# A change to a kernel

A Trainium2 kernel in Tile. Each change is traced through the code before it is run; then its result is given, and at the end why.

## The inputs

The reference program's inputs, by name, type and shape:

~~~text
L0_attn_a_x: float32 [4, 256, 256]
L0_attn_a_W_in: float32 [9248, 256]
L0_attn_a_conv_w: float32 [512, 1, 4]
L0_attn_a_conv_b: float32 [512]
L0_attn_a_A_log: float32 [32]
L0_attn_a_D_param: float32 [512]
L0_attn_a_dt_bias: float32 [32]
L0_attn_a_W_out: float32 [256, 512]
L0_attn_b_Wq: float32 [2048, 256]
L0_attn_b_Wk: float32 [2048, 256]
L0_attn_b_Wv: float32 [4096, 256]
L0_attn_b_Wo: float32 [256, 4096]
L0_attn_b_Wq_conv: float32 [2048, 128, 4]
L0_attn_b_bq_conv: float32 [2048]
L0_attn_b_Wk_conv: float32 [2048, 128, 4]
L0_attn_b_bk_conv: float32 [2048]
L0_attn_b_Wg: float32 [16, 256]
L0_attn_b_bg: float32 [16]
L0_attn_b_Wb: float32 [16, 256]
L0_attn_b_bb: float32 [16]
L0_ffn_gate_w: float32 [16, 256]
L0_ffn_sgate_w: float32 [1, 256]
L0_ffn_w13: float32 [16, 352, 256]
L0_ffn_w2: float32 [16, 256, 176]
L0_ffn_shared_gate_up_w: float32 [1408, 256]
L0_ffn_shared_down_w: float32 [256, 704]
~~~

## The kernel

This version passes the check below. Parts that the changes do not touch are left out, as marked.

~~~python
from contextlib import ExitStack
import concourse.bass as bass
import concourse.tile as tile
from concourse import mybir
from concourse._compat import with_exitstack
from concourse.ap import dram_disjoint_views
from concourse.masks import make_identity
F32 = mybir.dt.float32
FR = mybir.dt.float32r
BF = mybir.dt.bfloat16
I32 = mybir.dt.int32
AF = mybir.ActivationFunctionType
ALU = mybir.AluOpType
AX = mybir.AxisListType
P = 128
NB, SEQ, DM = 4, 256, 256
T = NB * SEQ
NT = T // P
KC = DM // P
MH, MHD, DI = 32, 16, 512
AH, VE = 16, 256
NE, TOPK, EI, SI = 16, 4, 176, 704
EH = EI // 2
NSH = (SI + P - 1) // P
SREST = SI % P
NSLOT = T * TOPK // P + NE - 1
SURE = T * TOPK // P + 4
NS2 = NSLOT + NSLOT % 2
MASKED = -1.0e30
@with_exitstack
def stack_kernel(
    ctx: ExitStack,
# ... lines 33 to 42 left out
    m_wout,
    a_wqk,
    a_wconv,
    a_bconv,
    a_wv,
# ... lines 48 to 55 left out
):
    nc = tc.nc
    const = ctx.enter_context(tc.tile_pool(name="const", bufs=1))
    resid = ctx.enter_context(tc.tile_pool(name="resid", bufs=1))
    small = ctx.enter_context(tc.tile_pool(name="small", bufs=1))
    wpool = ctx.enter_context(tc.tile_pool(name="wpool", bufs=3))
    dram = ctx.enter_context(tc.tile_pool(name="dram", bufs=1, space=bass.MemoryType.DRAM))
    psw = ctx.enter_context(tc.tile_pool(name="psw", bufs=4, space=bass.MemoryType.PSUM))
    psacc = ctx.enter_context(tc.tile_pool(name="psacc", bufs=1, space=bass.MemoryType.PSUM))
    def first(fn):
        def run(*args):
            with tc.high_priority(400):
                return fn(*args)
        return run
    def bank(name):
        return psw.tile([P, 512], F32, tag="bank", name=name)
    def acc_bank(j, name):
        return psacc.tile([P, 512], F32, tag=f"acc{j}", name=f"{name}_{j}")
    x = resid.tile([P, NT, DM], F32, tag="x", name="x")
    x_rows = x_in.rearrange("(t p) d -> p t d", p=P)
    for i in range(0, NT, 2):
        nc.sync.dma_start(x[:, i : i + 2, :], x_rows[:, i : i + 2, :])
    ident = const.tile([P, P], F32, tag="ident", name="ident")
    make_identity(nc, ident)
    upto = const.tile([P, P], F32, tag="upto", name="upto")
    nc.gpsimd.memset(upto, 1.0)
    nc.gpsimd.affine_select(
        out=upto, in_=upto, compare_op=ALU.is_ge, fill=0.0, base=0, pattern=[[1, P]], channel_multiplier=-1
    )
    after = const.tile([P, P], F32, tag="after", name="after")
    nc.gpsimd.memset(after, 1.0)
    nc.gpsimd.affine_select(
        out=after, in_=after, compare_op=ALU.is_gt, fill=0.0, base=0, pattern=[[-1, P]], channel_multiplier=1
    )
    fpool = rpool = None
    before = const.tile([P, P], BF, tag="before", name="before")
    nc.gpsimd.memset(before, 1.0)
    nc.gpsimd.affine_select(
        out=before, in_=before, compare_op=ALU.is_gt, fill=0.0, base=0, pattern=[[1, P]], channel_multiplier=-1
    )
    ones = const.tile([P, P], BF, tag="ones", name="ones")
    nc.gpsimd.memset(ones, 1.0)
    def counted(name, n, step, base, lane_step):
        ci = small.tile([P, n], I32, tag="counted", name=f"{name}_i", bufs=1)
        nc.gpsimd.iota(ci, pattern=[[step, n]], base=base, channel_multiplier=lane_step)
        c = const.tile([P, n], F32, tag=name, name=name)
        nc.vector.tensor_copy(c, ci)
        return c
# ... lines 104 to 106 left out
    convw = const.tile([P, DI // P, 4], F32, tag="convw", name="convw")
    nc.gpsimd.dma_start(convw, m_convw)
    convb = const.tile([P, DI // P], F32, tag="convb", name="convb")
    nc.gpsimd.dma_start(convb, m_convb)
    dpar = const.tile([P, DI // P], F32, tag="dpar", name="dpar")
    nc.gpsimd.dma_start(dpar, m_d)
    dtb = const.tile([P, MH], F32, tag="dtb", name="dtb")
    nc.gpsimd.dma_start(dtb, m_dtb.partition_broadcast(P))
    alog = const.tile([P, MH], F32, tag="alog", name="alog")
    nc.gpsimd.dma_start(alog, m_alog.partition_broadcast(P))
    bbg = const.tile([P, 2 * AH], F32, tag="bbg", name="bbg")
    nc.gpsimd.dma_start(bbg, a_bbg.partition_broadcast(P))
    bconv = const.tile([P, 2, AH], F32, tag="bconv", name="bconv")
    nc.gpsimd.dma_start(bconv, a_bconv)
    def halves(hi, lo, src, hi_eng, lo_eng):
        (hi_eng.copy if hi_eng is nc.scalar else hi_eng.tensor_copy)(hi, src)
        lo_eng.tensor_sub(lo, src, hi)
    def pair(pool, shape, tag, name, bufs=None):
        kw = {} if bufs is None else {"bufs": bufs}
        return (
            pool.tile(shape, FR, tag=f"{tag}_h", name=f"{name}_h", **kw),
            pool.tile(shape, FR, tag=f"{tag}_l", name=f"{name}_l", **kw),
        )
    def load_split(shape, src, tag, name, hi_eng, lo_eng, bufs=3, sbufs=2, pool=wpool):
        st = pool.tile(shape, F32, tag=f"{tag}_s", name=f"{name}_s", bufs=sbufs)
        nc.sync.dma_start(st, src)
        w = pair(pool, shape, tag, name, bufs)
        halves(w[0], w[1], st, hi_eng, lo_eng)
        return w
    def mm3(ps, a, b, start, stop, **kw):
        nc.tensor.matmul(ps, a[0], b[0], start=start, stop=False, **kw)
        nc.tensor.matmul(ps, a[0], b[1], start=False, stop=False, **kw)
        nc.tensor.matmul(ps, a[1], b[0], start=False, stop=stop, **kw)
    def at(w, *idx):
        return (w[0][idx], w[1][idx])
    def small_w(src, n, name):
        return load_split([P, KC, n], src, f"sw{n}", name, nc.scalar, nc.vector, bufs=1, sbufs=1)
    class Normed:
        def __init__(self, tag, rows=None):
            self.tag, self.rows, self.T, self.tok = tag, rows, [None, None], [None] * NT
            self.mv = small.tile([P, NT, 2], F32, tag="ln_mv", name=f"mv_{tag}", bufs=2)
            self.rstd = small.tile([P, NT], F32, tag="ln_rstd", name=f"rstd_{tag}", bufs=2)
        @first
        def stats(self, half):
            tag, mv = self.tag, self.mv
            H = NT // 2
            s = slice(half * H, (half + 1) * H)
            for i in range(half * H, (half + 1) * H):
                st = small.tile([P, 6], F32, tag="ln_st", name=f"st_{tag}_{i}", bufs=3)
                nc.vector.bn_stats(st, x[:, i, :])
                nc.vector.bn_aggr(mv[:, i, :], st)
            ve = small.tile([P, H], F32, tag="ln_ve", name=f"ve_{tag}_{half}", bufs=2)
            nc.vector.tensor_scalar_add(ve, mv[:, s, 1], 1e-5)
            sd = small.tile([P, H], F32, tag="ln_sd", name=f"sd_{tag}_{half}", bufs=2)
            nc.scalar.activation(sd, ve, AF.Sqrt)
            r0 = small.tile([P, H], F32, tag="ln_r0", name=f"r0_{tag}_{half}", bufs=2)
            nc.vector.reciprocal(r0, sd)
            t = small.tile([P, H], F32, tag="ln_t", name=f"t_{tag}_{half}", bufs=2)
# ... lines 165 to 168 left out
            for i in range(half * H, (half + 1) * H):
                xn = small.tile([P, DM], F32, tag="xn", name=f"xn_{tag}_{i}", bufs=NT)
# ... lines 171 to 177 left out
        def turn(self, half):
            H = NT // 2
            xT = pair(resid, [P, KC, 512], f"xT{half}", f"xT_{self.tag}_{half}")
            for k in range(KC):
                pt = bank(f"pt_{self.tag}_{half}_{k}")
                for j in range(H):
                    nc.tensor.transpose(pt[:, bass.ts(j, P)], self.tok[half * H + j][:, k * P : (k + 1) * P], ident)
                halves(xT[0][:, k], xT[1][:, k], pt, nc.scalar, nc.vector)
            self.T[half] = xT
    def tokens_first(v, zT, first_row, n):
        rows = slice(first_row, first_row + n)
        for i in range(v.shape[1]):
            nc.tensor.transpose(v[:, i, :], zT[rows, bass.ts(i, P)], ident[rows, rows])
    def feature_proj(ps, xn, w, half):
        for k in range(KC):
            mm3(ps, w(k), at(xn.T[half], slice(None), k), k == 0, k == KC - 1)
    def narrow_proj(v, xn, w, n, half, name):
        ps = bank(name)
        feature_proj(ps, xn, lambda k: at(w, slice(None), k), half)
        zT = small.tile([n, 512], F32, tag="zT", name=f"{name}_s", bufs=1)
        nc.scalar.copy(zT, ps[:n, :])
        tokens_first(v[:, half * (NT // 2) : (half + 1) * (NT // 2), :], zT, 0, n)
    def log1p_exp_neg_abs(z, n, tag):
        def t(what):
            return small.tile([P, NT, n], F32, tag=f"l1p_{what}_{n}", name=f"{what}_{tag}")
        y, u, w, e = t("y"), t("u"), t("w"), t("e")
        nc.vector.scalar_tensor_tensor(y, z, -1.0, z, ALU.mult, ALU.min)
        nc.scalar.activation(y, y, AF.Exp)
        nc.vector.tensor_scalar_add(u, y, 1.0)
# ... lines 207 to 213 left out
        nc.vector.tensor_mul(u, u, y)
        return u
    @first
    def tile_sums(g, nh, tag):
        res = []
        for what, tri in (("cum", upto), ("rest", after)):
            ps = bank(f"ps_{what}_{tag}")[:, : NT * nh].rearrange("p (t h) -> p t h", h=nh)
            nc.tensor.matmul(ps, tri, g, start=True, stop=True)
            s = small.tile([P, NT * MH], F32, tag=what, name=f"{what}_{tag}")
            s = s[:, : NT * nh].rearrange("p (t h) -> p t h", h=nh)
            nc.vector.tensor_copy(s, ps)
            res.append(s)
        return res
    @first
    def rows_to_dram(src, nh, dst, tag):
        flat = src.rearrange("p t h -> p (t h)")
        per = P // nh
        for g in range(NT * nh // P):
            ps = bank(f"ps_rt_{tag}_{g}")
            nc.tensor.transpose(ps[:, :P], flat[:, g * P : (g + 1) * P], ident)
            s = small.tile([P, P], F32, tag="rt", name=f"rt_{tag}_{g}", bufs=2)
            nc.vector.tensor_copy(s, ps[:, :P])
            for j in range(per):
                nc.sync.dma_start(dst[:, g * per + j, :], s[j * nh : (j + 1) * nh, :])
    def decays(dec, rows_d, cum, rest, h):
        rv = rows_d[h : h + 1].rearrange("h (b t) l -> h b t l", t=2)
        nc.sync.dma_start(dec[:, :, 0:2, :], rv.to_broadcast([P, NB, 2, P]))
        nc.sync.dma_start(dec[:, :, 2, :], rv[:, :, 1, :].to_broadcast([P, NB, P]))
        def cols(c, t):
            return c.rearrange("p (b t) h -> p b t h", t=2)[:, :, t, h : h + 1].to_broadcast([P, NB, P])
        for k, op, c, t in ((0, nc.vector.tensor_sub, cum, 0), (1, nc.vector.tensor_add, rest, 0), (2, nc.vector.tensor_sub, cum, 1)):
            op(dec[:, :, k, :], dec[:, :, k, :], cols(c, t))
        for k in (0, 2):
            diag = dec[:, :, k, :]
            nc.gpsimd.affine_select(
                out=diag,
                in_=diag,
                compare_op=ALU.is_ge,
                fill=MASKED,
                base=0,
                pattern=[[0, NB], [1, P]],
                channel_multiplier=-1,
            )
        nc.scalar.activation(dec, dec, AF.Exp)
    def scores(sc, dec, kT, qT, tag):
        for b in range(NB):
            ps = bank(f"sc_{tag}_{b}")
            first, second = bass.ds(b * SEQ, P), bass.ds(b * SEQ + P, P)
            nc.tensor.matmul(ps[:, :SEQ], kT[:, first], qT[:, bass.ts(b, SEQ)], start=True, stop=True)
            nc.tensor.matmul(ps[:, SEQ : SEQ + P], kT[:, second], qT[:, second], start=True, stop=True)
            nc.vector.tensor_mul(
                sc[:, b], ps[:, : SEQ + P].rearrange("p (k l) -> p k l", l=P), dec[:, b]
            )
    def add_transposed(acc, half, pool, tag):
        o = pool.tile([P, KC, 512], F32, tag="oT", name=f"oT_{tag}_{half}", bufs=1)
        for k in range(KC):
            (nc.scalar.copy if k else nc.vector.tensor_copy)(o[:, k], acc[k])
        for i2 in range(2):
            ps = bank(f"pt_{tag}_{half}_{i2}")
            i0 = half * 4 + i2 * 2
            for j in range(2):
                for k in range(KC):
                    nc.tensor.transpose(
                        ps[:, j * DM + k * P : j * DM + (k + 1) * P], o[:, k, bass.ts(2 * i2 + j, P)], ident
                    )
            nc.vector.tensor_add(x[:, i0 : i0 + 2, :], x[:, i0 : i0 + 2, :], ps.rearrange("p (t d) -> p t d", d=DM))
    def mixer_a(xn, nxt):
        NC4 = DI // P
        with ExitStack() as lctx:
            big = lctx.enter_context(tc.tile_pool(name="a_big", bufs=1))
            pro = tc.tile_pool(name="a_pro", bufs=2)
            work = pro.__enter__()
            valT = [big.tile([P, T], F32, tag=f"valT{c}", name=f"valT{c}") for c in range(NC4)]
            val = [big.tile([P, NT, 4, 48], F32, tag=f"val{c}", name=f"val{c}") for c in range(NC4)]
            gateT = [big.tile([P, T], F32, tag=f"gateT{c}", name=f"gateT{c}") for c in range(NC4)]
            for c in range(NC4):
                nc.gpsimd.memset(val[c][:, :, :, MHD : 2 * MHD], 0.0)
            wvg, vps = [None] * NC4, [None] * NC4
            def val_gate(c, half):
                if half == 0:
                    wvg[c] = load_split([P, 2, KC, P], m_wvg[c], "w512", f"wvg_{c}", nc.scalar, nc.vector)
                    vps[c] = work.tile([P, NB, SEQ + 3], F32, tag="vp", name=f"vp_{c}")
                    nc.gpsimd.memset(vps[c][:, :, 0:3], 0.0)
                w, vp = wvg[c], vps[c]
                ps = bank(f"ps_val_{c}_{half}")
                feature_proj(ps, xn, lambda k: at(w, slice(None), 0, k), half)
                nc.scalar.copy(vp[:, 2 * half : 2 * half + 2, 3:], ps.rearrange("p (b l) -> p b l", l=SEQ))
                ps = bank(f"ps_gate_{c}_{half}")
                feature_proj(ps, xn, lambda k: at(w, slice(None), 1, k), half)
                nc.scalar.activation(gateT[c][:, bass.ts(half, 512)], ps, AF.Silu)
            def convolve(c):
                vp = vps[c]
                acc = valT[c].rearrange("p (b l) -> p b l", l=SEQ)
                nc.vector.tensor_scalar(
                    acc, vp[:, :, 0:SEQ], convw[:, c, 0:1], convb[:, c : c + 1], ALU.mult, ALU.add
                )
                for j in range(1, 4):
                    nc.vector.scalar_tensor_tensor(
                        acc, vp[:, :, j : j + SEQ], convw[:, c, j : j + 1], acc, ALU.mult, ALU.add
                    )
                nc.scalar.activation(acc, acc, AF.Silu)
            def turn_values(c):
                for half in range(2):
                    pt = bank(f"pt_val_{c}_{half}")
                    for j in range(4):
                        nc.tensor.transpose(pt[:, bass.ts(j, P)], valT[c][:, bass.ts(4 * half + j, P)], ident)
                    pv = pt.rearrange("p (t g e d) -> p t g e d", t=4, e=2, d=MHD)
                    for e in range(2):
                        nc.vector.tensor_copy(
                            val[c][:, 4 * half : 4 * half + 4, :, 32 * e : 32 * e + MHD], pv[:, :, :, e, :]
                        )
            wdt = small_w(m_wdt, P, "wdt")
            zdt = acc_bank(0, "z_dt")[:, : NT * MH].rearrange("p (t n) -> p t n", n=MH)
            @first
            def log_decays():
                z = small.tile([P, NT, MH], F32, tag="z_dt", name="z_dt")
                nc.vector.tensor_add(z, zdt, dtb.unsqueeze(1).to_broadcast([P, NT, MH]))
                l1p = log1p_exp_neg_abs(z, MH, "dt")
                nc.vector.scalar_tensor_tensor(z, z, 0.0, l1p, ALU.max, ALU.add)
                ea = small.tile([P, MH], F32, tag="ea", name="ea")
                nc.scalar.activation(ea, alog, AF.Exp)
                nc.vector.scalar_tensor_tensor(
                    z, z, -1.0, ea.unsqueeze(1).to_broadcast([P, NT, MH]), ALU.mult, ALU.mult
                )
                return z
            xn.stats(0)
            xn.turn(0)
            xn.stats(1)
            val_gate(0, 0)
# ... lines 343 to 354 left out
            cum_d = dram.tile([MH, NT, P], F32, tag="cum_a", name="cum_a")
# ... lines 356 to 363 left out
            work = lctx.enter_context(tc.tile_pool(name="a_work", bufs=2))
            def project(h):
                w = load_split([P, 2, KC, P], m_wbc[h], "w512", f"wbc_{h}", nc.scalar, nc.vector)
                dec = work.tile([P, NB, 3, P], F32, tag="dec", name=f"dec_{h}", bufs=5)
                decays(dec, cum_d, cum, rest, h)
                bc = []
                for s in range(2):
                    t = work.tile([P, T], F32, tag=f"bc{s}", name=f"bc{s}_{h}")
# ... lines 372 to 376 left out
                return h, dec, bc
            def score(h, dec, bc):
                scores(dec, dec, bc[0], bc[1], f"a{h}")
                return h, dec
# ... lines 381 to 397 left out
            def drain(pend):
                nonlocal group, yps
                group.append(score(*pend))
                if len(group) == 4:
# ... lines 402 to 406 left out
                    if p == 1:
                        for half in range(2):
                            cols = bass.ts(half, 512)
                            y = gateT[c][:, cols]
                            tmp = work.tile([P, 512], F32, tag="ytmp", name=f"ytmp_{c}_{half}", bufs=1)
# ... lines 412 to 453 left out
    def route(tag, lg):
        nk = NT * TOPK
        H = NT // 2
        r = {}
        def t(name, shape, dtype=F32):
            return rpool.tile(shape, dtype, tag=name, name=f"{name}_{tag}")
# ... lines 460 to 487 left out
        def ranks():
            ps = acc_bank(1, f"ps_rank_{tag}")
            pre = ps[:, : NT * NE].rearrange("p (t e) -> p t e", e=NE)
            tot = ps[:, NT * NE : NT * NE + NE]
            nc.tensor.matmul(pre, before, mb, start=True, stop=False, skip_group_check=True)
            for j in range(1, NT):
                nc.tensor.matmul(
                    pre[:, j:, :], ones, mb[:, : NT - j, :], start=False, stop=j == NT - 1, skip_group_check=True
                )
            for i in range(NT):
                nc.tensor.matmul(tot, ones, mb[:, i, :], start=False, stop=i == NT - 1, skip_group_check=True)
            r["pre"], r["tot"] = pre, tot
        @first
        def numbered():
            a, b = cnt
            nc.vector.tensor_single_scalar(a[:, :, NE:], rep[:, :, :NE], 0.0, ALU.is_lt)
            m = t("mask", [P, NT, NE])
            nc.vector.tensor_copy(m, a[:, :, NE:])
            for sh in (1, 2, 4, 8):
                nc.vector.tensor_add(b[:, :, NE:], a[:, :, NE:], a[:, :, NE - sh : 2 * NE - sh])
                a, b = b, a
            nc.vector.tensor_mul(m, m, a[:, :, NE:])
            r["cnt"] = m
# ... lines 511 to 548 left out
        def inverse(q):
            oh = rpool.tile([P, NT, P], FR, tag="oh", name=f"oh_{tag}_{q}", bufs=2)
            js = bass.ts(q, NT)
            def spread(what, n):
                return what[:, js].unsqueeze(2).to_broadcast([P, NT, n])
# ... lines 554 to 556 left out
            os = rpool.tile([P, NT, NS2], FR, tag="os", name=f"os_{tag}_{q}", bufs=2)
# ... lines 558 to 563 left out
        def inverse_sum(q):
            if q == 0:
                r["tab"] = acc_bank(2, f"ps_tab_{tag}")[:, :NS2]
            oh, os = r["inv", q]
            for j in range(NT):
                nc.tensor.matmul(
                    r["tab"], oh[:, j], os[:, j], start=q + j == 0, stop=q == TOPK - 1 and j == NT - 1
                )
        @first
        def inverse_table():
            tab = r["tab"]
            ti = fpool.tile([P, NS2], I32, tag="ti", name=f"ti_{tag}")
            nc.vector.tensor_single_scalar(ti, tab, -1.0, ALU.add)
            gi = fpool.tile([P, NS2], I32, tag="gi", name=f"gi_{tag}")
            nc.vector.tensor_single_scalar(gi, ti, T - 1, ALU.bitwise_and)
            wi = fpool.tile([P, NS2], I32, tag="wi", name=f"wi_{tag}")
            nc.vector.tensor_single_scalar(wi, ti, 2 * TOPK * T - 1, ALU.bitwise_and)
            r["gather"], r["scatter"] = gi, wi
        def owners():
# ... lines 583 to 591 left out
            ei = fpool.tile([1, NSLOT], I32, tag="ei", name=f"ei_{tag}")
            nc.vector.tensor_single_scalar(ei, ef, float(NE - 1), ALU.min)
            used = fpool.tile([1, 1], I32, tag="used", name=f"used_{tag}")
            nc.vector.tensor_copy(used, r["end"][0:1, NE - 1 : NE])
            r["owner"], r["used"] = ei, used
        def picked():
            pick = t("pick", [P, TOPK, NT, NE])
            for k in range(TOPK):
                nc.vector.scalar_tensor_tensor(
                    pick[:, k], r["cnt"], float(k + 1), wts[:, :, :NE], ALU.is_equal, ALU.mult
                )
            ck = fpool.tile([P, TOPK, NT], F32, tag="ck", name=f"ck_{tag}")
            nc.vector.tensor_reduce(ck, pick, AX.X, ALU.add)
            r["ck"] = ck
        return r, weights, ranks, numbered, bases, inverse, inverse_sum, inverse_table, owners, picked
    def ffn(tag, xn, nxt):
        nonlocal fpool, rpool
        with ExitStack() as fctx:
            fpool = fctx.enter_context(tc.tile_pool(name=f"f_{tag}", bufs=1))
            w13 = fpool.tile([P, NE, KC, 2 * EI], F32, tag="w13", name=f"w13_{tag}")
            w2e = fpool.tile([EH, NE, 2, DM], F32, tag="w2e", name=f"w2e_{tag}")
            sdn = fpool.tile([P, NSH, DM], F32, tag="sdn", name=f"sdn_{tag}")
            hT = [fpool.tile([P, T], F32, tag=f"hT{c}", name=f"hT_{tag}_{c}") for c in range(NSH)]
            sg = fpool.tile([P, NT], F32, tag="sg", name=f"sg_{tag}")
            with ExitStack() as lctx:
                rpool = lctx.enter_context(tc.tile_pool(name=f"r_{tag}", bufs=1))
                lg = acc_bank(0, f"ps_router_{tag}")[:, : NT * (NE + 1)].rearrange("p (t n) -> p t n", n=NE + 1)
                r, weights, ranks, numbered, bases, inverse, inverse_sum, inverse_table, owners, picked = route(tag, lg)
                wsh = [None] * NSH
                def fetch(c):
                    wsh[c] = load_split([P, 2, KC, P], f_sgu[c], "w512", f"sgu_{tag}_{c}", nc.scalar, nc.gpsimd)
                def up(c, half):
                    w = wsh[c]
                    pg, pu = bank(f"pg_{tag}_{c}_{half}"), bank(f"pu_{tag}_{c}_{half}")
                    feature_proj(pg, xn, lambda k: at(w, slice(None), 0, k), half)
                    feature_proj(pu, xn, lambda k: at(w, slice(None), 1, k), half)
                    if c == 0:
                        route_rows(half, pg)
                    nr = SREST if c == 0 else P
                    s = rpool.tile([P, 512], F32, tag="silu", name=f"silu_{tag}_{c}_{half}", bufs=2)
                    nc.scalar.activation(s[:nr], pg[:nr], AF.Silu)
                    nc.vector.tensor_mul(hT[c][:nr, bass.ts(half, 512)], s[:nr], pu[:nr])
                @first
                def route_rows(half, pg):
                    rows = slice(SREST, SREST + NE + 1)
                    lT = rpool.tile([P, 512], F32, tag="lT", name=f"lT_{tag}_{half}", bufs=1)
                    nc.scalar.copy(lT[rows], pg[rows])
                    tokens_first(lg[:, half * (NT // 2) : (half + 1) * (NT // 2), :], lT, SREST, NE + 1)
# ... lines 640 to 678 left out
            with ExitStack() as lctx:
                work = lctx.enter_context(tc.tile_pool(name=f"s_{tag}", bufs=3))
                yk = nc.dram_tensor(f"yk_{tag}", [TOPK * T, DM], F32, kind="Internal").ap()
                yks = dram_disjoint_views(yk, NSLOT)
                def ring(n, shape, name, pool=work, dtype=F32):
                    return [pool.tile(shape, dtype, tag=f"{name}{i}", name=f"{name}{i}_{tag}", bufs=1) for i in range(n)]
                AHEAD = 6
# ... lines 686 to 695 left out
                def gather(s):
                    xg = xgs[s % AHEAD]
                    nc.gpsimd.indirect_dma_start(
                        out=xg,
                        out_offset=None,
                        in_=xn.rows[:, :],
                        in_offset=bass.IndirectOffsetOnAxis(ap=r["gather"][:, s : s + 1], axis=0),
                        bounds_check=T - 1,
                        oob_is_err=False,
                    )
                def turn(s):
                    ps, xg, xs = px[s % 2], xgs[s % AHEAD], xss[s % 3]
                    for k in range(KC):
                        nc.tensor.transpose(ps[:, bass.ts(k, P)], xg[:, bass.ts(k, P)], ident)
                    halves(xs[0], xs[1], ps[:, :DM].rearrange("p (k t) -> p k t", t=P), nc.scalar, nc.vector)
                def expert(s):
                    e = nc.values_load(
                        r["owner"][0:1, s : s + 1],
                        engines=[mybir.EngineType.PE, mybir.EngineType.Activation, mybir.EngineType.DVE],
                        min_val=0,
                        max_val=NE - 1,
                        skip_runtime_bounds_check_because="counts at most 16 experts, and takes the least of that and 15",
                    )
                    st["e", s] = e
                    halves(wss[s % 2][0], wss[s % 2][1], w13[:, e], nc.scalar, nc.vector)
                def gate_up(s):
                    gu, xs, g, h = pgu[s % 2][:, : 2 * EI], xss[s % 3], gs[s % 2], hs[s % 2]
                    for k in range(KC):
                        mm3(gu, at(xs, slice(None), k), at(wss[s % 2], slice(None), k), k == 0, k == KC - 1)
                    nc.scalar.activation(g, gu[:, :EI], AF.Silu)
                    nc.vector.tensor_mul(h, g, gu[:, EI:])
                def turn_back(s):
                    ps, h, ht = ph[s % 2], hs[s % 2], hss[s % 3]
                    for j in range(2):
                        nc.tensor.transpose(ps[:EH, bass.ts(j, P)], h[:, bass.ts(j, EH)], ident)
                    nc.vector.tensor_copy(ht, ps[:EH, :DM].rearrange("p (j t) -> p j t", t=P))
                def down_out(s):
                    y, ht, ys = py[s % 2][:, :DM], hss[s % 3], yss[s % 3]
                    for j in range(2):
                        nc.tensor.matmul(y, ht[:, j], w2e[:, st["e", s], j, :], start=j == 0, stop=j == 1)
                    nc.scalar.copy(ys, y)
                    nc.gpsimd.indirect_dma_start(
                        out=yks[s][:, :],
                        out_offset=bass.IndirectOffsetOnAxis(ap=r["scatter"][:, s : s + 1], axis=0),
                        in_=ys,
                        in_offset=None,
                        bounds_check=TOPK * T - 1,
                        oob_is_err=False,
                    )
                for s in range(AHEAD):
# ... lines 746 to 752 left out
                with ExitStack() as arms:
                    for s in range(-2, NSLOT + 2):
                        if s - 2 >= SURE and (s - 2 - SURE) % 2 == 0:
                            arms.enter_context(tc.If(used > s - 2))
                        if 0 <= s + 1 < NSLOT:
# ... lines 758 to 768 left out
            with ExitStack() as lctx:
                work = lctx.enter_context(tc.tile_pool(name=f"c_{tag}", bufs=3))
                yv = yk.rearrange("(k t p) d -> p t k d", k=TOPK, p=P)
                for i in range(NT):
                    yt = work.tile([P, TOPK, DM], F32, tag="yt", name=f"yt_{tag}_{i}", bufs=3)
                    nc.sync.dma_start(yt, yv[:, i])
                    acc = acc_bank(i % 4, f"ps_sdn_{tag}_{i}")[:, :DM]
                    for c in range(NSH):
                        nr = SREST if c == 0 else P
                        nc.tensor.matmul(
                            acc, hT[c][:nr, bass.ts(i, P)], sdn[:nr, c], start=c == 0, stop=c == NSH - 1,
                        )
                    nc.vector.scalar_tensor_tensor(
                        x[:, i, :], acc, sg[:, i : i + 1], x[:, i, :], ALU.mult, ALU.add
                    )
                    for k in range(TOPK):
                        nc.vector.scalar_tensor_tensor(
                            x[:, i, :], yt[:, k, :], r["ck"][:, k, i : i + 1], x[:, i, :], ALU.mult, ALU.add
                        )
                    if nxt is None:
                        nc.sync.dma_start(out[i * P : (i + 1) * P, :], x[:, i, :])
                    elif i == NT // 2 - 1:
                        nxt.stats(0)
# ... lines 792 to 794 left out
    def mixer_b(xn, nxt):
        with ExitStack() as lctx:
            big = lctx.enter_context(tc.tile_pool(name="b_big", bufs=1))
            work = lctx.enter_context(tc.tile_pool(name="b_work", bufs=2))
            xt = pair(big, [P, NT, DM], "xt", "xt_b")
            wbg = small_w(a_wbg, P, "wbg")
            zbg = bank("z_bg")[:, : NT * 2 * AH].rearrange("p (t n) -> p t n", n=2 * AH)
            raws = []
            for s in range(2):
                r = pair(big, [P, NB, SEQ + 3], f"raw{s}", f"raw{s}")
                for t in r:
                    nc.gpsimd.memset(t[:, :, 0:3].bitcast(F32), 0.0)
                raws.append(r)
            acc = [[acc_bank(2 * half + k, "acc_b") for k in range(KC)] for half in range(2)]
            ALLP = slice(None)
            cum = rest = rows_d = None
            @first
            def log_gates():
                zb = small.tile([P, NT, 2 * AH], F32, tag="z_dt", name="z_b")
                nc.vector.tensor_add(zb, zbg, bbg.unsqueeze(1).to_broadcast([P, NT, 2 * AH]))
                l1p = log1p_exp_neg_abs(zb, 2 * AH, "beta")
                nc.vector.scalar_tensor_tensor(zb, zb, 0.0, l1p, ALU.min, ALU.subtract)
                return zb
            @first
            def gate_rows(zb):
                cum, rest = tile_sums(zb[:, :, :AH], AH, "b")
                gated = small.tile([P, NT, AH], F32, tag="gated", name="gated")
                nc.vector.tensor_add(gated, cum, zb[:, :, AH:])
                rows_d = dram.tile([AH, NT, P], F32, tag="rows_b", name="rows_b")
                return cum, rest, gated, rows_d
            def fetch(h):
                w = load_split([P, 2, KC, P], a_wqk[h], "w512", f"wqk_{h}", nc.scalar, nc.vector)
                wcv = [
                    load_split(
                        [P, 4, P], a_wconv[h, s], "wcv", f"wcv_{h}_{s}", nc.scalar, nc.vector,
                        bufs=2, sbufs=2, pool=work,
                    )
                    for s in range(2)
                ]
                return w, wcv
            def decay(h):
                dec[h] = work.tile([P, NB, 3, P], F32, tag="dec", name=f"dec_b{h}", bufs=3)
                decays(dec[h], rows_d, cum, rest, h)
            def proj(h, w, half):
                for s in range(2):
                    raw = raws[s]
                    ps = bank(f"ps_qk_{h}_{s}_{half}")
                    feature_proj(ps, xn, lambda k: at(w, ALLP, s, k), half)
                    pv = ps.rearrange("p (b l) -> p b l", l=SEQ)
                    b2 = slice(2 * half, 2 * half + 2)
                    halves(raw[0][:, b2, 3:], raw[1][:, b2, 3:], pv, nc.scalar, nc.vector)
            def conv(h, wcv):
                qk[h] = []
                for s in range(2):
                    raw = raws[s]
                    r = work.tile([P, T], F32, tag=f"qk{s}", name=f"qk_{h}_{s}")
                    for half in range(2):
                        ps = bank(f"ps_cv_{h}_{s}_{half}")
                        b2 = slice(2 * half, 2 * half + 2)
                        for j in range(4):
                            mm3(ps, at(wcv[s], ALLP, j), at(raw, ALLP, b2, slice(j, j + SEQ)), j == 0, j == 3)
                        nc.scalar.activation(r[:, bass.ts(half, 512)], ps, AF.Silu, bias=bconv[:, s, h : h + 1])
                    qk[h].append(r)
            def value_out(h):
                wv = load_split([P, 2, DM], a_wv[h], "w512", f"wv_{h}", nc.scalar, nc.vector)
                wo = load_split([P, 2, DM], a_wo[h], "w512", f"wo_{h}", nc.scalar, nc.vector)
                ps = bank(f"ps_m_{h}")
                for f in range(KC):
                    for v in range(2):
                        mm3(ps[:, bass.ts(f, DM)], at(wv, ALLP, v, bass.ts(f, P)), at(wo, ALLP, v), v == 0, v == 1)
                m[h] = pair(work, [P, KC, DM], "m", f"m_{h}", 4)
                halves(m[h][0], m[h][1], ps.rearrange("p (f d) -> p f d", d=DM), nc.scalar, nc.vector)
            def mixed(g, half, between=lambda: None):
                S, ms = st["S"], [m.pop(2 * g) if half else m[2 * g], m.pop(2 * g + 1) if half else m[2 * g + 1]]
                o = pair(work, [P, KC, 2, 512], "o", f"o_{g}_{half}", 1)
                for bb in range(2):
                    b = 2 * half + bb
                    for f in range(KC):
                        ps = bank(f"ps_o_{g}_{b}_{f}")
                        pv = ps.rearrange("p (h l) -> p h l", h=2)
                        cf = bass.ts(f, P)
                        mm3(
                            pv.rearrange("p h (t l) -> p h t l", l=P),
                            at(xt, ALLP, 2 * b, cf), at(S, ALLP, ALLP, b, slice(0, 2)), True, False,
                            skip_group_check=True,
                        )
                        mm3(
                            pv[:, :, P:],
                            at(xt, ALLP, 2 * b + 1, cf), at(S, ALLP, ALLP, b, 2), False, True,
                            skip_group_check=True,
                        )
                        c2 = bass.ts(bb, SEQ)
                        halves(o[0][:, f, :, c2], o[1][:, f, :, c2], pv, nc.scalar, nc.vector)
                between()
                for hh in range(2):
                    for k in range(KC):
                        for f in range(KC):
                            mm3(
                                acc[half][k],
                                at(ms[hh], ALLP, f, bass.ts(k, P)),
                                at(o, ALLP, f, hh),
                                g == 0 and hh == 0 and f == 0,
                                g == AH // 2 - 1 and hh == 1 and f == 1,
                            )
            st, m, dec, qk = {}, {}, {}, {}
            def score(h):
                if h % 2 == 0:
                    st["S"] = pair(work, [P, 2, NB, 3, P], "S", f"S_{h}", 1)
                d = dec.pop(h)
                scores(d, d, qk[h][1], qk.pop(h)[0], f"b{h}")
                for b in range(NB):
                    halves(st["S"][0][:, h % 2, b], st["S"][1][:, h % 2, b], d[:, b], nc.scalar, nc.gpsimd)
            w0, wcv0 = fetch(0)
            for i in range(NT // 2):
                halves(xt[0][:, i], xt[1][:, i], xn.tok[i], nc.scalar, nc.gpsimd)
            narrow_proj(zbg, xn, wbg, 2 * AH, 0, "ps_bg_0")
            proj(0, w0, 0)
            value_out(0)
            value_out(1)
            xn.turn(1)
            narrow_proj(zbg, xn, wbg, 2 * AH, 1, "ps_bg_1")
            proj(0, w0, 1)
            zb = log_gates()
            for i in range(NT // 2, NT):
                halves(xt[0][:, i], xt[1][:, i], xn.tok[i], nc.scalar, nc.gpsimd)
            conv(0, wcv0)
            cum, rest, gated, rows_d = gate_rows(zb)
            rows_to_dram(gated, AH, rows_d, "b")
            decay(0)
            decay(1)
            for h in range(1, AH):
                w, wcv = fetch(h)
                proj(h, w, 0)
                proj(h, w, 1)
                if h > 1:
                    score(h - 1)
                if h % 2 == 0:
                    decay(h)
                    decay(h + 1)
                conv(h, wcv)
                if h == 1:
                    score(0)
                if h % 2 == 0:
                    for half in range(2):
                        mixed(h // 2 - 1, half, lambda: value_out(h + half))
            score(AH - 1)
            mixed(AH // 2 - 1, 0)
            add_transposed(acc[0], 0, work, "b")
            nxt.stats(0)
            mixed(AH // 2 - 1, 1)
            nxt.turn(0)
            add_transposed(acc[1], 1, work, "b")
            nxt.stats(1)
    def ffn_rows(tag):
        return dram.tile([T, DM], F32, tag=f"xn_{tag}", name=f"xn_d_{tag}")
# ... lines 950 to 954 left out
def _laid_out(i):
    import numpy as np
    def k_major(w):
        return w.reshape(w.shape[0], KC, P).transpose(2, 1, 0)
    def padded(w, n):
        return np.concatenate([w, np.zeros((n - w.shape[0],) + w.shape[1:], w.dtype)])
    def chunks(*ws):
        return np.stack([w.reshape(-1, P, KC, P).transpose(0, 3, 2, 1) for w in ws], axis=2)
    a = {n[len("L0_attn_a_") :]: np.asarray(v) for n, v in i.items() if n.startswith("L0_attn_a_")}
    b = {n[len("L0_attn_b_") :]: np.asarray(v) for n, v in i.items() if n.startswith("L0_attn_b_")}
    f = {n[len("L0_ffn_") :]: np.asarray(v) for n, v in i.items() if n.startswith("L0_ffn_")}
    w_in = a["W_in"]
    conv = [b[n].reshape(AH, P, P, 4).transpose(0, 2, 3, 1) for n in ("Wq_conv", "Wk_conv")]
    sgu = f["shared_gate_up_w"]
    def shared(w, *more):
        return np.concatenate([padded(np.concatenate([w[SI - SREST :], *more]), P), w[: SI - SREST]])
    bc = w_in[2 * DI : 2 * DI + 2 * MH * P].reshape(2, MH * P, DM)
    arrays = {
# ... lines 973 to 981 left out
        "m_wout": a["W_out"].T.reshape(DI // P, P, DM),
        "a_wqk": chunks(b["Wq"], b["Wk"]),
        "a_wconv": np.stack(conv, axis=1),
        "a_bconv": np.stack([b[n].reshape(AH, P).T for n in ("bq_conv", "bk_conv")], axis=1),
        "a_wv": b["Wv"].reshape(AH, 2, P, DM).transpose(0, 2, 1, 3),
        "a_wbg": k_major(padded(np.concatenate([b["Wb"], b["Wg"]]), P)),
        "a_bbg": np.concatenate([b["bb"], b["bg"]]),
        "a_wo": b["Wo"].T.reshape(AH, 2, P, DM).transpose(0, 2, 1, 3),
        "f_w13": f["w13"].reshape(NE, 2 * EI, KC, P).transpose(0, 3, 2, 1),
        "f_w2": f["w2"].reshape(NE, DM, 2, EH).transpose(0, 3, 2, 1),
        "f_sgu": chunks(shared(sgu[:SI], f["gate_w"], f["sgate_w"]), shared(sgu[SI:])),
        "f_sdown": shared(f["shared_down_w"].T).reshape(NSH, P, DM).transpose(1, 0, 2),
    }
    return {n: np.ascontiguousarray(v) for n, v in arrays.items()}
def kernel(**inputs):
    import concourse.bacc as _bacc
    import concourse.tile as _tile
    from concourse import mybir as _mybir
    from concourse.bass_utils import run_bass_kernel_spmd as _run
    nc = _bacc.Bacc("TRN2", target_bir_lowering=False, num_devices=1)
    arrays, args = {}, []
    for name, v in _laid_out(inputs).items():
        arrays[f"in_{name}_dram"] = v
        args.append(nc.dram_tensor(f"in_{name}_dram", v.shape, _mybir.dt.from_np(v.dtype), kind="ExternalInput").ap())
    args.append(nc.dram_tensor("out_0_dram", (T, DM), F32, kind="ExternalOutput").ap())
    with _tile.TileContext(nc) as tc:
        stack_kernel(tc, *args)
    r = _run(nc, [arrays], core_ids=[0])
    return r.results[0]["out_0_dram"].reshape(NB, SEQ, DM)
~~~

## The check

Each version is built for the chip and then run in the instruction-level simulator with its race detector on. The run must end, and the outputs must be finite and agree with the reference within bounds. A version can fail by a data race, a semaphore race, a deadlock, NaN or inf, wrong values, a read of memory that it has not written, or a refusal by the build. The simulator fills memory that was never written with NaN and refuses most reads of bytes that still belong to an earlier tile. Tile gives a tile its slot at its first write; tiles of one tag take their slots in the order in which the code first writes them, while other ready work may be reordered; a deadlock over slots is found when the kernel is built.

## Change 1, to the kernel above

~~~diff
--- before.py
+++ after.py
@@ -26,6 +26,7 @@
 NSLOT = T * TOPK // P + NE - 1
 SURE = T * TOPK // P + 4
 NS2 = NSLOT + NSLOT % 2
+HS = SEQ // 2
 MASKED = -1.0e30
 @with_exitstack
 def stack_kernel(
@@ -255,8 +256,8 @@
                 channel_multiplier=-1,
             )
         nc.scalar.activation(dec, dec, AF.Exp)
-    def scores(sc, dec, kT, qT, tag):
-        for b in range(NB):
+    def scores(sc, dec, kT, qT, tag, bs=range(NB)):
+        for b in bs:
             ps = bank(f"sc_{tag}_{b}")
             first, second = bass.ds(b * SEQ, P), bass.ds(b * SEQ + P, P)
             nc.tensor.matmul(ps[:, :SEQ], kT[:, first], qT[:, bass.ts(b, SEQ)], start=True, stop=True)
@@ -799,12 +800,12 @@
             xt = pair(big, [P, NT, DM], "xt", "xt_b")
             wbg = small_w(a_wbg, P, "wbg")
             zbg = bank("z_bg")[:, : NT * 2 * AH].rearrange("p (t n) -> p t n", n=2 * AH)
-            raws = []
-            for s in range(2):
-                r = pair(big, [P, NB, SEQ + 3], f"raw{s}", f"raw{s}")
-                for t in r:
-                    nc.gpsimd.memset(t[:, :, 0:3].bitcast(F32), 0.0)
-                raws.append(r)
+            even = pair(big, [P, NB, HS + 2], "even", "even")
+            diff = pair(big, [P, 2, NB, HS + 2], "diff", "diff")
+            for t in even:
+                nc.gpsimd.memset(t[:, :, 0:1].bitcast(F32), 0.0)
+            for t in diff:
+                nc.gpsimd.memset(t[:, :, :, 0:1].bitcast(F32), 0.0)
             acc = [[acc_bank(2 * half + k, "acc_b") for k in range(KC)] for half in range(2)]
             ALLP = slice(None)
             cum = rest = rows_d = None
@@ -823,38 +824,46 @@
                 rows_d = dram.tile([AH, NT, P], F32, tag="rows_b", name="rows_b")
                 return cum, rest, gated, rows_d
             def fetch(h):
-                w = load_split([P, 2, KC, P], a_wqk[h], "w512", f"wqk_{h}", nc.scalar, nc.vector)
-                wcv = [
-                    load_split(
-                        [P, 4, P], a_wconv[h, s], "wcv", f"wcv_{h}_{s}", nc.scalar, nc.vector,
-                        bufs=2, sbufs=2, pool=work,
-                    )
-                    for s in range(2)
-                ]
-                return w, wcv
+                return load_split([P, 2, KC, P], a_wqk[h], "w512", f"wqk_{h}", nc.scalar, nc.vector)
+            def fetch_conv(h, s):
+                st = work.tile([P, 6, P], F32, tag="wcv_s", name=f"wcv_{h}_{s}_s", bufs=2)
+                nc.sync.dma_start(st[:, 0:4], a_wconv[h, s])
+                nc.gpsimd.tensor_add(st[:, 4:6], st[:, 0:4:2], st[:, 1:4:2])
+                w = pair(work, [P, 6, P], "wcv", f"wcv_{h}_{s}", 2)
+                halves(w[0], w[1], st, nc.scalar, nc.vector)
+                return w
             def decay(h):
                 dec[h] = work.tile([P, NB, 3, P], F32, tag="dec", name=f"dec_b{h}", bufs=3)
                 decays(dec[h], rows_d, cum, rest, h)
-            def proj(h, w, half):
-                for s in range(2):
-                    raw = raws[s]
-                    ps = bank(f"ps_qk_{h}_{s}_{half}")
-                    feature_proj(ps, xn, lambda k: at(w, ALLP, s, k), half)
-                    pv = ps.rearrange("p (b l) -> p b l", l=SEQ)
-                    b2 = slice(2 * half, 2 * half + 2)
-                    halves(raw[0][:, b2, 3:], raw[1][:, b2, 3:], pv, nc.scalar, nc.vector)
-            def conv(h, wcv):
-                qk[h] = []
-                for s in range(2):
-                    raw = raws[s]
-                    r = work.tile([P, T], F32, tag=f"qk{s}", name=f"qk_{h}_{s}")
-                    for half in range(2):
-                        ps = bank(f"ps_cv_{h}_{s}_{half}")
-                        b2 = slice(2 * half, 2 * half + 2)
-                        for j in range(4):
-                            mm3(ps, at(wcv[s], ALLP, j), at(raw, ALLP, b2, slice(j, j + SEQ)), j == 0, j == 3)
-                        nc.scalar.activation(r[:, bass.ts(half, 512)], ps, AF.Silu, bias=bconv[:, s, h : h + 1])
-                    qk[h].append(r)
+            def proj(h, w, s, half):
+                ps = bank(f"ps_qk_{h}_{s}_{half}")
+                feature_proj(ps, xn, lambda k: at(w, ALLP, s, k), half)
+                pv = ps.rearrange("p (b i e) -> p b i e", e=2, b=2)
+                re, ro = pv[:, :, :, 0], pv[:, :, :, 1]
+                b2, body = slice(2 * half, 2 * half + 2), slice(1, HS + 1)
+                d = work.tile([P, 2, 2, HS], F32, tag="d", name=f"d_{h}_{s}_{half}", bufs=2)
+                halves(even[0][:, b2, body], even[1][:, b2, body], re, nc.scalar, nc.vector)
+                nc.vector.tensor_single_scalar(d[:, 0, :, 0:1], re[:, :, 0:1], -1.0, ALU.mult)
+                nc.vector.tensor_sub(d[:, 0, :, 1:], ro[:, :, : HS - 1], re[:, :, 1:])
+                nc.vector.tensor_sub(d[:, 1], re, ro)
+                halves(diff[0][:, :, b2, body], diff[1][:, :, b2, body], d, nc.scalar, nc.vector)
+            def conv(h, s, w):
+                ps = [bank(f"ps_cv_{h}_{s}_{i}") for i in range(3)]
+                for i, (r, js) in enumerate(
+                    ((even, (4, 5)), (at(diff, ALLP, 0), (0, 2)), (at(diff, ALLP, 1), (1, 3)))
+                ):
+                    for j in range(2):
+                        mm3(ps[i], at(w, ALLP, js[j]), at(r, ALLP, ALLP, slice(j, j + HS)), j == 0, j == 1)
+                both = work.tile([P, 512], F32, tag="both", name=f"both_{h}_{s}", bufs=1)
+                nc.scalar.copy(both, ps[0])
+                t = work.tile([P, T], F32, tag=f"qk{s}", name=f"qk_{h}_{s}", bufs=2 - s)
+                tv = t.rearrange("p (i e) -> p i e", e=2)
+                nc.vector.tensor_add(tv[:, :, 0], ps[1], both)
+                nc.vector.tensor_sub(tv[:, :, 1], both, ps[2])
+                for half in range(2):
+                    c = bass.ts(half, 512)
+                    nc.scalar.activation(t[:, c], t[:, c], AF.Silu, bias=bconv[:, s, h : h + 1])
+                qk[h, s] = t
             def value_out(h):
                 wv = load_split([P, 2, DM], a_wv[h], "w512", f"wv_{h}", nc.scalar, nc.vector)
                 wo = load_split([P, 2, DM], a_wo[h], "w512", f"wo_{h}", nc.scalar, nc.vector)
@@ -897,46 +906,60 @@
                                 g == AH // 2 - 1 and hh == 1 and f == 1,
                             )
             st, m, dec, qk = {}, {}, {}, {}
-            def score(h):
-                if h % 2 == 0:
+            def score(h, bs=range(NB)):
+                if h % 2 == 0 and 0 in bs:
                     st["S"] = pair(work, [P, 2, NB, 3, P], "S", f"S_{h}", 1)
-                d = dec.pop(h)
-                scores(d, d, qk[h][1], qk.pop(h)[0], f"b{h}")
-                for b in range(NB):
+                d = dec[h]
+                scores(d, d, qk[h, 1], qk[h, 0], f"b{h}", bs)
+                for b in bs:
                     halves(st["S"][0][:, h % 2, b], st["S"][1][:, h % 2, b], d[:, b], nc.scalar, nc.gpsimd)
-            w0, wcv0 = fetch(0)
+            w = fetch(0)
             for i in range(NT // 2):
                 halves(xt[0][:, i], xt[1][:, i], xn.tok[i], nc.scalar, nc.gpsimd)
             narrow_proj(zbg, xn, wbg, 2 * AH, 0, "ps_bg_0")
-            proj(0, w0, 0)
+            proj(0, w, 0, 0)
             value_out(0)
             value_out(1)
             xn.turn(1)
             narrow_proj(zbg, xn, wbg, 2 * AH, 1, "ps_bg_1")
-            proj(0, w0, 1)
+            proj(0, w, 0, 1)
+            wcv = [fetch_conv(0, 0), None]
             zb = log_gates()
             for i in range(NT // 2, NT):
                 halves(xt[0][:, i], xt[1][:, i], xn.tok[i], nc.scalar, nc.gpsimd)
-            conv(0, wcv0)
+            wcv[1] = fetch_conv(0, 1)
             cum, rest, gated, rows_d = gate_rows(zb)
+            conv(0, 0, wcv[0])
             rows_to_dram(gated, AH, rows_d, "b")
+            proj(0, w, 1, 0)
+            proj(0, w, 1, 1)
             decay(0)
             decay(1)
+            w = fetch(1)
+            wcv[0] = fetch_conv(1, 0)
+            conv(0, 1, wcv[1])
             for h in range(1, AH):
-                w, wcv = fetch(h)
-                proj(h, w, 0)
-                proj(h, w, 1)
-                if h > 1:
+                g = h // 2 - 1
+                proj(h, w, 0, 0)
+                proj(h, w, 0, 1)
+                wcv[1] = fetch_conv(h, 1)
+                if h % 2 == 0:
                     score(h - 1)
-                if h % 2 == 0:
                     decay(h)
                     decay(h + 1)
-                conv(h, wcv)
-                if h == 1:
-                    score(0)
-                if h % 2 == 0:
-                    for half in range(2):
-                        mixed(h // 2 - 1, half, lambda: value_out(h + half))
+                else:
+                    score(h - 1, range(NB // 2))
+                conv(h, 0, wcv[0])
+                proj(h, w, 1, 0)
+                proj(h, w, 1, 1)
+                if h + 1 < AH:
+                    w = fetch(h + 1)
+                    wcv[0] = fetch_conv(h + 1, 0)
+                if g >= 0:
+                    mixed(g, h % 2, lambda: value_out(h))
+                if h % 2:
+                    score(h - 1, range(NB // 2, NB))
+                conv(h, 1, wcv[1])
             score(AH - 1)
             mixed(AH // 2 - 1, 0)
             add_transposed(acc[0], 0, work, "b")
~~~

### Trace

1. The hunks in order.
 - `HS = SEQ // 2` is 128.
 - `scores` takes `bs`, a subset of the batches 0..3.
 - `raws` (two pairs of [P,4,259]) gives way to `even` [P,4,130] and `diff` [P,2,4,130] pairs in `big`. Only column 0 of each is cleared.
 - `fetch` loses the conv weights. `fetch_conv` stages [P,6,P] under tag `wcv_s` and splits it into `wcv`, both with bufs=2.
 - `proj` handles one `s` and one half. It reads the PSUM bank as even and odd columns and uses a new tag `d` (bufs=2).
 - `conv` handles one `s` with three `bank` tiles and a new tag `both` (bufs=1). `qk0` has bufs=2 and `qk1` has bufs=1.
 - `score` takes `bs`, and makes a new `S` pair (bufs=1) if `h % 2 == 0 and 0 in bs`.
 - The driver loop is reordered: one `mixed` half per head, and `score` of even heads split in two.

2. Is the new filter the same convolution? The old one gives y[t] = w0·x[t-3] + w1·x[t-2] + w2·x[t-1] + w3·x[t].
 - `st[:, 4:6]` receives w0+w1 and w2+w3 from `st[:, 0:4:2]` and `st[:, 1:4:2]`.
 - Column i+1 of `even` is x[2i], so bank 0 gives (w0+w1)x[2i-2] + (w2+w3)x[2i].
 - Column i+1 of `diff` 0 is x[2i-1]-x[2i]. For i=0 it is -x[0], written by the `tensor_single_scalar`. With w0, w2, bank 1 plus `both` gives y[2i].
 - Column i+1 of `diff` 1 is x[2i]-x[2i+1]. With w1, w3, `both` minus bank 2 gives y[2i+1].
 - Column 0 is zero in all of them, and columns 1..128 are written by `body`. Column 129 is never read, since the slices end at j+HS = 129 exclusive. The algebra closes.

3. Operands of `proj`. `nc.vector.tensor_sub(d[:, 0, :, 1:], ro[:, :, : HS - 1], re[:, :, 1:])` and `nc.vector.tensor_sub(d[:, 1], re, ro)` each take both inputs from `pv`, a view of one PSUM bank. The Trainium skill's page "PSUM — Partial Sum Buffer" says a VectorE instruction may take at most one tensor input from PSUM; given two, the chip reads the second as zeros and reports no error. On the chip `d` would therefore be wrong. Whether the build refuses this or the simulator models it is not shown. `conv` does copy `ps[0]` into `both` first, so its additions have one PSUM input each. This fault stays open as to how it would be reported.

4. PSUM slots. `psw` has 4 banks. `zbg` holds one until `log_gates`, which is issued before `conv(0, 0, wcv[0])`. A conv writes three banks and each has its reader inside the same call, so the following `bank` can be granted. In each bank one accumulation group spans all 512 columns: NB·HS = 512. Start is at j == 0 and stop at j == 1, six matmuls. No stuck slot here.

5. `wcv`, bufs=2. First writes run (0,0), (0,1), (1,0), (1,1). The (1,0) fetch needs the slot of (0,0), whose reader `conv(0, 0, ...)` comes earlier in the code. `fetch_conv(1, 1)` at h=1 needs that of (0,1), read by `conv(0, 1, ...)` before the loop. A middle trip has the same order. The last, h=15, skips the next fetch.

6. `w512`, bufs=3. At h=2 `fetch(3)` follows the last `proj` of w 2, then `value_out(2)` inside `mixed` takes two more. That is three live at most. At the start w 0 stays live through `proj(0, w, 1, 1)` while `value_out(0)` and `value_out(1)` use the other two slots from the free pool. Closed.

7. `qk` and `dec`. `qk1` has one slot: conv(h,1) is last in trip h. At odd h it follows `score(h - 1, range(NB // 2, NB))`; at even h it follows the full `score(h - 1)`. So head h-1 has been read. `qk0` needs heads h-1 and h, and has two slots. `dec` has three: at h=2 `score(1)` precedes `decay(2)` and `decay(3)`, and head 0 is finished at h=1. Closed.

8. `m`, bufs=4. At h=2 `mixed(0, 0, ...)` reads m[0], m[1] and makes m[2]. At h=3 `mixed(0, 1, ...)` pops 0 and 1 and makes m[3]. Four are live, four slots.

9. `S`, bufs=1. The question is whether `mixed` at odd h reads the `S` tile that was written for its group.
 - h=1: `score(0, range(2))` makes pair S_0 and writes head 0, b=0,1. g is -1, so no `mixed`. `score(0, range(2, 4))` writes b=2,3, with no new pair since 0 is not in `bs`.
 - h=2: `score(1)` writes head 1, all b, into S_0. `mixed(0, 0)` reads S_0 at b=0,1, all written.
 - h=3: the branch `score(h - 1, range(NB // 2))` is `score(2, range(2))`. 2 % 2 is 0 and 0 is in `bs`, so `st["S"]` becomes a new pair, S_2. Only `[:, 0, 0]` and `[:, 0, 1]` of it are written.
 - Still h=3: `mixed(0, 1, ...)` runs `S = st["S"]`, which is now S_2. It has b = 2·half + bb = 2, 3 and reads `at(S, ALLP, ALLP, b, slice(0, 2))` for both heads.
 - The writers of S_2 at b=2,3 are `score(2, range(2, 4))`, called after this `mixed`, and `score(3)` at h=4. No write of those bytes under S_2 precedes the read.

10. Could one slot make that read harmless? S_2 takes the same bytes as S_0, so the b=2,3 data of group 0 would physically lie there. That appears to be the intent: replace b=0,1 while b=2,3 await `mixed`. But the name used is S_2, a new tile with its own writes; the bytes at b=2,3 were last written by S_0. The check states that most reads of bytes which still belong to an earlier tile are refused. The first matmul of `mixed(0, 1)` at b=2 is such a read on every schedule, as its only S_2 writers come later in the code. The same recurs at h=5, 7, ..., 15.

11. Remaining places. The last calls, `score(AH - 1)`, `mixed(AH // 2 - 1, 0)` and the half 1 after it, read S_14 complete: head 14 from both halves at h=15, head 15 from the full `score`. In space, `big` loses 4160 bytes, its tiles padded to 32 bytes. `work` gains 6144 for `wcv`, 4096 for `d` and 2048 for `both`, and loses 4096 for `qk1`. That nets 4032 bytes; the total cannot be formed from the printed lines.

12. Weighing. Two faults stand. The stale-tile read of step 9 is certain on every schedule and matches a stated refusal. The two-PSUM subtraction of step 3 comes earlier in the run, but its described effect is silent zeros, seen only at the final comparison unless the build refuses it. The forecast is a refusal at the first odd-trip `mixed`, at h=3, for reading bytes of `S` that still belong to the previous pair; a build refusal over the PSUM operands is the main alternative.

Verdict before the run: it reads memory that it has not written, or goes out of bounds (chance of passing: 4 in 100).

### Result

The version was refused by the build.

~~~text
AssertionError: tensor_tensor: in0 and in1 cannot both be in PSUM; an instruction reads at most one non-scalar input from PSUM (copy one to SBUF first)
  line 1031, in kernel: stack_kernel(tc, *args)
  line 976, in stack_kernel: mixer_b(nb, nf2)
  line 920, in mixer_b: proj(0, w, 0, 0)
  line 847, in proj: nc.vector.tensor_sub(d[:, 0, :, 1:], ro[:, :, : HS - 1], re[:, :, 1:])
~~~

## Trying a fix

Step 3 found it: line 847 of the message is the `tensor_sub` into `d[:, 0, :, 1:]`, whose inputs `ro` and `re` share a PSUM bank; the `d[:, 1]` subtraction repeats it. One input must come from SBUF. Step 9's renamed `S` needs a separate pair per half.

~~~diff
--- before.py
+++ after.py
@@ -845,6 +845,7 @@
                 halves(even[0][:, b2, body], even[1][:, b2, body], re, nc.scalar, nc.vector)
                 nc.vector.tensor_single_scalar(d[:, 0, :, 0:1], re[:, :, 0:1], -1.0, ALU.mult)
-                nc.vector.tensor_sub(d[:, 0, :, 1:], ro[:, :, : HS - 1], re[:, :, 1:])
-                nc.vector.tensor_sub(d[:, 1], re, ro)
+                nc.scalar.copy(d[:, 1], re)
+                nc.vector.tensor_sub(d[:, 0, :, 1:], ro[:, :, : HS - 1], d[:, 1, :, 1:])
+                nc.vector.tensor_sub(d[:, 1], d[:, 1], ro)
                 halves(diff[0][:, :, b2, body], diff[1][:, :, b2, body], d, nc.scalar, nc.vector)
             def conv(h, s, w):
@@ -875,5 +876,5 @@
                 halves(m[h][0], m[h][1], ps.rearrange("p (f d) -> p f d", d=DM), nc.scalar, nc.vector)
             def mixed(g, half, between=lambda: None):
-                S, ms = st["S"], [m.pop(2 * g) if half else m[2 * g], m.pop(2 * g + 1) if half else m[2 * g + 1]]
+                S, ms = st["S", half], [m.pop(2 * g) if half else m[2 * g], m.pop(2 * g + 1) if half else m[2 * g + 1]]
                 o = pair(work, [P, KC, 2, 512], "o", f"o_{g}_{half}", 1)
                 for bb in range(2):
@@ -885,10 +886,10 @@
                         mm3(
                             pv.rearrange("p h (t l) -> p h t l", l=P),
-                            at(xt, ALLP, 2 * b, cf), at(S, ALLP, ALLP, b, slice(0, 2)), True, False,
+                            at(xt, ALLP, 2 * b, cf), at(S, ALLP, ALLP, bb, slice(0, 2)), True, False,
                             skip_group_check=True,
                         )
                         mm3(
                             pv[:, :, P:],
-                            at(xt, ALLP, 2 * b + 1, cf), at(S, ALLP, ALLP, b, 2), False, True,
+                            at(xt, ALLP, 2 * b + 1, cf), at(S, ALLP, ALLP, bb, 2), False, True,
                             skip_group_check=True,
                         )
@@ -908,10 +909,12 @@
             st, m, dec, qk = {}, {}, {}, {}
             def score(h, bs=range(NB)):
-                if h % 2 == 0 and 0 in bs:
-                    st["S"] = pair(work, [P, 2, NB, 3, P], "S", f"S_{h}", 1)
+                for half in range(2):
+                    if h % 2 == 0 and 2 * half in bs:
+                        st["S", half] = pair(work, [P, 2, 2, 3, P], f"S{half}", f"S{half}_{h}", 1)
                 d = dec[h]
                 scores(d, d, qk[h, 1], qk[h, 0], f"b{h}", bs)
                 for b in bs:
-                    halves(st["S"][0][:, h % 2, b], st["S"][1][:, h % 2, b], d[:, b], nc.scalar, nc.gpsimd)
+                    S, bb = st["S", b // 2], b % 2
+                    halves(S[0][:, h % 2, bb], S[1][:, h % 2, bb], d[:, b], nc.scalar, nc.gpsimd)
             w = fetch(0)
             for i in range(NT // 2):
~~~

Each subtraction now reads `ro` from PSUM and the even columns from `d[:, 1]`, with no extra space. The two `S` tags together keep the old size, and `mixed` at odd h reads half 1 before `score` replaces it. What remains is the change's own risk: the unprinted total of `work`, which gains 4096 bytes, the three-dimensional `diff` patterns, and rounding of the rearranged filter. These make a pass likely rather than sure. Chance of passing: 76 in 100.

The patched version was refused by the build.

~~~text
ValueError: Not enough space for pool "b_work" with 114 kb per partition, max_allocated=0 in MemoryType.SB. There was 113.71875 kb per partition left
  Pool allocated at kernel.py:799
  line 1034, in kernel: stack_kernel(tc, *args)
~~~

### A second try, on top of the first

The run shows that the first refusal, at line 847, is gone and that a second fault which it hid now shows. Pool `b_work` asks for 114 kb per partition where 113.71875 kb is left, so it is 0.28125 kb, or 288 bytes, too large. The first patch added no tile bytes: the two `S` tags hold what the one held. The change itself brought the growth of step 11: 6144 for `wcv`, 4096 for `d`, 2048 for `both`, less 4096 for `qk1`. The new tag `d` holds [P, 2, 2, HS] in F32, which is 2·2·128·4 = 2048 bytes, in two slots. A repair has to free at least 288 bytes. One slot of `d` suffices, since every read of a `d` tile lies in the `proj` call that writes it; `wcv` has two tiles live across calls.

~~~diff
--- before.py
+++ after.py
@@ -842,5 +842,5 @@
                 re, ro = pv[:, :, :, 0], pv[:, :, :, 1]
                 b2, body = slice(2 * half, 2 * half + 2), slice(1, HS + 1)
-                d = work.tile([P, 2, 2, HS], F32, tag="d", name=f"d_{h}_{s}_{half}", bufs=2)
+                d = work.tile([P, 2, 2, HS], F32, tag="d", name=f"d_{h}_{s}_{half}", bufs=1)
                 halves(even[0][:, b2, body], even[1][:, b2, body], re, nc.scalar, nc.vector)
                 nc.vector.tensor_single_scalar(d[:, 0, :, 0:1], re[:, :, 0:1], -1.0, ALU.mult)
~~~

The pool falls by 2048 bytes to 112 kb, which leaves 1.71875 kb spare. A later `proj` merely waits for the two `halves` instructions of the earlier one before it writes `d`, so no slot cycle arises. The pool is refused only once its tiles are known, so the `mixer_b` calls have been traced. Scheduling, the simulated run and the rounding of the rearranged filter against the bounds remain untested. Chance of passing: 85 in 100.

The patched version passed the check.

The run confirms that the pool fits and the reordered calls neither deadlock nor race in the check; nothing was run on a chip. The first patch cures the operand fault. The second cures the want of space and gives up the second `d` slot, so a later `proj` waits for the earlier `halves`. No run tested the `S` split alone. The first try's "which gains 4096 bytes" is false: `work` gained 8192, `big` lost 4160, and 4032 is the net of both.

## Why change 1 failed

The deciding rule is the limit of one tensor input from PSUM, stated by the build and by the Trainium skill's page "PSUM — Partial Sum Buffer". Before the change, `proj` read PSUM only through `halves`, whose subtraction takes the high part from SBUF.

The second rule is space: a pool must fit in what the open pools leave of each partition. The change enlarged `work` by more than `big` shrank, and the excess was 288 bytes more than the spare room could take.

On a chip. The build refuses this version, so no program exists and nothing reaches a chip.

The trace in hindsight. Step 3 quoted both faulty subtractions and the rule they break, then left open how the fault would be reported. Step 12 was the wrong one: it took "silent zeros, seen only at the final comparison" as the likelier course and ranked the `S` read first. An operand limit of this kind can be met as what the check lists as "a refusal by the build", and building precedes every simulated read.

Step 11 netted the growth of both pools and stopped, since the printed lines give no total. Step 12 then left space out of the weighing, and the second refusal came from there.

Steps 9 and 10 agree with the code: `score(2, range(NB // 2))` rebinds `st["S"]` before `mixed(0, 1, ...)` reads batches 2 and 3 for both heads. No run reached that read as the change wrote it. The patched version has a separate pair for each half, and its pass does not show how the read would have been reported.

To carry over. When a change combines PSUM data elementwise, be it views of one bank or tiles in two, check that each VectorE instruction has at most one tensor input in PSUM. Rank a broken operand rule that the builder can see above any fault that only a simulated run would meet, and keep a net growth in space as a second risk of the build.
